# A change to a kernel

A Trainium2 kernel in Tile. Each change is traced through the code before it is run; then its result is given, and at the end why.

## The inputs

From the reference program:

~~~python
kernel_name = 'mk_conv_seq_d2_conv_nchw128_68a323'
~~~

The reference program's inputs, by name, type and shape:

~~~text
x: float32 [4, 128, 128, 128]
L0_conv_ln1_g: float32 [128]
L0_conv_ln1_b: float32 [128]
L0_conv_w_qkv: float32 [128, 384]
L0_conv_w_out: float32 [128, 128]
L0_conv_b_out: float32 [128]
L0_conv_ln2_g: float32 [128]
L0_conv_ln2_b: float32 [128]
L0_conv_w_p0: float32 [128, 256]
L0_conv_b_p0: float32 [256]
L0_conv_dw_k: float32 [256, 1, 5, 5]
L0_conv_bn_g: float32 [256]
L0_conv_bn_b: float32 [256]
L0_conv_w_p2: float32 [256, 128]
L0_conv_b_p2: float32 [128]
L1_conv_w1: float32 [128, 128, 3, 3]
L1_conv_w2: float32 [128, 128, 3, 3]
L1_conv_gamma1: float32 [128]
L1_conv_beta1: float32 [128]
L1_conv_gamma2: float32 [128]
L1_conv_beta2: float32 [128]
~~~

## The kernel

This version passes the check below. Parts that the changes do not touch are left out, as marked.

~~~python
from contextlib import ExitStack, nullcontext
import concourse.bass as bass
import concourse.tile as tile
from concourse import bass_isa, mybir
from concourse.masks import make_identity
from concourse._compat import with_exitstack
F32 = mybir.dt.float32
F8 = mybir.dt.float8e4
AF = mybir.ActivationFunctionType
ALU = mybir.AluOpType
AX = mybir.AxisListType
P = 128
HEADS = 4
HD = P // HEADS
RS = 16
STEP = RS - 2
NR = (P - RS) // STEP + 1
NT = RS * RS
RB = 4
# ... lines 20 to 28 left out
GR = 16
CW = P // 2
KD = 2 * (GR + 4)
NCK = 8
NG = P // GR + 1
UW = 4 * NG * CW - CW
# ... lines 35 to 38 left out
def layers(
# ... lines 40 to 42 left out
    flag: bass.AP,
    x: bass.AP,
    ln1_g: bass.AP,
    ln1_b: bass.AP,
    w_qkv: bass.AP,
    w_out: bass.AP,
    b_out: bass.AP,
    ln2_g: bass.AP,
    ln2_b: bass.AP,
    w_p0: bass.AP,
    b_p0: bass.AP,
    dw_k: bass.AP,
    bn_g: bass.AP,
    bn_b: bass.AP,
    w_p2: bass.AP,
    b_p2: bass.AP,
    w1: bass.AP,
    w2: bass.AP,
    gamma1: bass.AP,
    beta1: bass.AP,
    gamma2: bass.AP,
    beta2: bass.AP,
    out: bass.AP,
):
    nc = tc.nc
    B = x.shape[0]
    PSUM = bass.MemoryType.PSUM
    tag = "s" if safe else "f"
    const = ctx.enter_context(tc.tile_pool(name=f"const_{tag}", bufs=1))
    dram = ctx.enter_context(
        tc.tile_pool(name=f"dram_{tag}", bufs=1, space=bass.MemoryType.DRAM)
    )
    xf_d = [dram.tile([P, P * P], F32, name=f"xf_d{b}") for b in range(B)]
    y2_d = [dram.tile([4 * GR, P, NG, CW], F32, name=f"y2_d{b}") for b in range(B - 1)]
    y2_d.append(dram.tile([4 * GR, NG, P, CW], F32, name=f"y2_d{B - 1}"))
    cv_d = [dram.tile([P // GR, 2 * P, GR * P], F32, name=f"cv_d{b}") for b in range(B - 1)]
    cv_d.append(dram.tile([2 * P, GR * P * P // GR], F32, name=f"cv_d{B - 1}"))
    dw_d = [
        dram.tile([NCK, 2, 2 * n, 3 * 8 * 32], F32, name=f"dw_d{m}") for m, n in enumerate((2 * GR, KD - 2 * GR))
    ]
    pad_d = dram.tile([2 * GR + 3, 7, 2 * P], F32, name="pad_d")
# ... lines 84 to 90 stand in the diff
        used[0] += n
        nc.sync.dma_start(out=t, in_=v.rearrange("(h p) -> p h", p=P))
        return t
    nc.scalar.preload_act_table_set("natural_log_exp_and_others")
    ident = const.tile([P, P], F32, name="ident")
    make_identity(nc, ident)
# ... lines 97 to 102 stand in the diff
    nc.sync.dma_start(out=wqkv, in_=w_qkv)
    g1, b1 = vector(ln1_g, "g1"), vector(ln1_b, "b1")
    wo = const.tile([P, P], F32, name="wo")
    nc.sync.dma_start(out=wo, in_=w_out)
    bo = vector(b_out, "bo")
    g2, b2 = vector(ln2_g, "g2"), vector(ln2_b, "b2")
    wp0 = const.tile([P, 2, P], F32, name="wp0")
    nc.sync.dma_start(out=wp0, in_=w_p0.rearrange("p (h m) -> p h m", h=2))
    bp0 = vector(b_p0, "bp0")
    with (
        tc.tile_pool(name=f"prep_{tag}", bufs=1) as prep,
        tc.tile_pool(name=f"ps_p_{tag}", bufs=1, space=PSUM) as ps_p,
    ):
        center = prep.tile([P, P], F32, name="center")
        nc.vector.tensor_scalar(center, ident, -1.0 / P, None, ALU.add)
        nc.vector.tensor_scalar(wqkv[:, :P], wqkv[:, :P], float(HD) ** -0.5, None, ALU.mult)
        pb = ps_p.tile([P, 8], F32, name="pb")
        nc.tensor.matmul(pb[:, 0:1], wqkv[:, :P], b1, start=True, stop=True)
        nc.vector.tensor_copy(qb, pb[:, 0:1])
        bv = prep.tile([P, 1], F32, name="bv")
        nc.tensor.matmul(pb[:, 1:2], wqkv[:, 2 * P :], b1, start=True, stop=True)
# ... lines 124 to 126 left out
        for h in range(2):
            nc.tensor.matmul(pb[:, 3 + h : 4 + h], wp0[:, h, :], b2, start=True, stop=True)
        nc.vector.tensor_tensor(bp0, pb[:, 3:5], bp0, ALU.add)
        nc.vector.tensor_scalar(wqkv, wqkv, g1, None, ALU.mult)
        nc.vector.tensor_scalar(wp0, wp0, g2, None, ALU.mult)
        for w in (wqkv, wp0.rearrange("p h m -> p (h m)")):
            n = w.shape[1]
# ... lines 134 to 138 left out
    units = [(b, 0, P // GR) for b in range(B - 1)] + [(B - 1, 0, 4), (B - 1, 4, 4)]
    sctx = ctx.enter_context(ExitStack())
    stp = sctx.enter_context(tc.tile_pool(name=f"st0_{tag}", bufs=1))
    st0 = stp.tile([P, NCK, 2, 4, len(units), 6], F32, name="st0")
# ... lines 143 to 147 left out
    U = 2 * RB * P
    pixel_units = [(b, k) for b in range(B) for k in range(NU2)]
    lctx, ld, loaded = ctx.enter_context(ExitStack()), [], {}
    def pixels(k):
        return slice(k * U, (k + 1) * U)
    def load(n, engine=nc.sync):
        b, k = pixel_units[n]
        cv = ld[0].tile([P, 2, U], F32, name="cv")
        src, px = (cv_d[b][k // 2], pixels(k % 2)) if b < B - 1 else (cv_d[b], pixels(k))
        engine.dma_start(out=cv, in_=src.rearrange("(h p) n -> p h n", p=P)[:, :, px])
        loaded[n] = [cv]
    def load_xf(n, engine=nc.sync):
        b, k = pixel_units[n]
        xf = ld[0].tile([P, U], F32, name="xfl")
        if b < B - 1:
            engine.dma_start(out=xf, in_=xf_d[b][:, pixels(k)])
        else:
            engine.dma_start(
# ... lines 166 to 168 left out
        loaded[n].append(xf)
    def first_loads():
        for n in range(2):
            load(n, nc.scalar)
            load_xf(n, nc.scalar)
    with ExitStack() as actx:
        pool = lambda name, bufs, **k: actx.enter_context(
            tc.tile_pool(name=f"{name}_{tag}", bufs=bufs, **k)
# ... lines 177 to 180 left out
        rowp = pool("rowp", 4, space=bass.MemoryType.DRAM)
# ... lines 182 to 185 left out
        pool = lambda name, bufs: bctx.enter_context(tc.tile_pool(name=f"{name}_{tag}", bufs=bufs))
        xp, yp, sums = pool("xp", 2), pool("yp", 2), pool("sums", 1)
        att, attn_t, attn_v = pool("att", 2 if safe else 4), pool("attn_t", 2), pool("attn_v", 2)
        y2t = [[y2p.tile([P, RB, 2, CW], F32, name=f"y2_{h}{n}") for n in range(2)] for h in range(2)]
        ut_ = [up.tile([P, UW], F32, name=f"u{n}") for n in range(3)]
        wt_ = [up.tile([P, 3, 8, 32], F32, name=f"w{n}") for n in range(3)]
        for w in wt_:
            nc.gpsimd.memset(w, 0.0)
        def turned(ring):
            ring.append(ring.pop(0))
            return ring[-1]
        stores = []
        xb, xr, yr, qs, kr, ob = {}, {}, {}, {}, {}, {}
        def scratch(n):
            return turned(ut_)[:, :n]
# ... lines 201 to 203 left out
        def band_matrices():
            held = {}
            def zeros():
                zero = scratch(28 * CW)
# ... lines 208 to 216 left out
            def edge(b, m, n, g):
                nc.gpsimd.dma_start(
                    out=rows_in(b, g, m, n), in_=held["zero"][:, : n * CW].rearrange("p (n x) -> p n x", x=CW)
# ... lines 220 to 231 left out
            def by_outputs(ro):
                for eo in range(2):
                    nc.sync.dma_start(
                        out=band_d[2 * ro + eo].rearrange("s (r e) c -> r s (e c)", e=2),
                        in_=bass.AP(
                            pad_d.tensor,
                            pad_d[GR - 1 - ro, 1 - eo, 0:1].offset,
# ... lines 239 to 241 left out
            def load(c, s):
                by_m = scratch(32 * 64)[:KD].rearrange("p (m c) -> p m c", m=32)
                nc.sync.dma_start(
                    out=by_m, in_=band_d[:, s, :, c : c + 64].rearrange("m p c -> p m c")
                )
                held[c, s] = by_m
            def turn(c, s, half):
                if half == 0:
                    held["c"] = scratch(32 * 64)[:KD]
                by_m, by_c = held[c, s], held["c"]
                nc.vector.tensor_copy(
                    by_c[:, half * 1024 : half * 1024 + 1024].rearrange("p (c m) -> p m c", m=32),
                    by_m[:, :, 32 * half : 32 * half + 32],
                )
                if half:
                    del held[c, s]
                    h, k = divmod(c // 16, NCK)
                    for m, d in enumerate(dw_d):
                        n = d.shape[2] // 2
# ... lines 261 to 269 left out
            def several(*steps):
                def run_all():
                    for s in steps:
                        s()
                return run_all
# ... lines 275 to 277 left out
            edges = [
                (b, 2 * GR * half + m, n, g)
                for b in range(B) for half in range(2)
                for m, n, g in ((0, 4, 0), (4, 4 if b == B - 1 else 28, NG - 1))
            ]
            for ro in range(GR):
                steps.append(several(*each(edge, edges[ro : ro + 1]), lambda ro=ro: by_outputs(ro)))
            steps += [lambda: None, lambda: load(*pieces[0])]
            def clear():
                for t in ut_:
                    nc.gpsimd.memset(t, 0.0)
            for n, p in enumerate(pieces):
                steps.append(
                    several(lambda p=p: turn(*p, 0), *each(load, pieces[n + 1 : n + 2]))
                )
                steps.append(lambda p=p: turn(*p, 1))
            steps.append(clear)
            return steps
        def quantised(n, w):
            q = const.tile([P, 9, P], F8, name=f"wq{n}")
            ks = const.tile([P, 1], F32, name=f"kscale{n}")
            wq.append(q)
            kscale.append(ks)
            held = {}
            def load():
                held["w"] = scratch(9 * P)
                nc.sync.dma_start(out=held["w"], in_=w)
            def largest():
                am = small.tile([P, 1], F32, name="am", bufs=2)
# ... lines 307 to 309 left out
            def spread():
                row = held["row"]
                held["am"] = dev.tile([P, 256], F32, name="rstd")[:, :P]
                nc.sync.dma_start(out=held["am"], in_=bass.AP(row.tensor, row.offset, [[0, P], [1, P]]))
            def scales():
                alpha = held["alpha"] = small.tile([P, 1], F32, name="alpha", bufs=2)
                nc.vector.tensor_reduce(alpha, held["am"], AX.X, ALU.max)
                nc.vector.tensor_scalar(alpha, alpha, 1e-12, None, ALU.add)
                nc.vector.tensor_scalar(ks, alpha, 1.0 / 105.0, None, ALU.mult)
                held["ra"] = small.tile([P, 1], F32, name="ra", bufs=2)
                nc.vector.reciprocal(held["ra"], alpha)
            def clip():
                nc.vector.tensor_scalar(held["w"], held["w"], held["ra"], 1.0, ALU.mult, ALU.min)
            def widen():
                nc.vector.tensor_scalar(held["w"], held["w"], -1.0, 7.0, ALU.max, ALU.mult)
            def to_int():
                nc.vector.tensor_scalar(held["w"], held["w"], ROUND, None, ALU.add)
            def to_f8():
                nc.vector.tensor_scalar(
                    q.rearrange("p t o -> p (t o)"), held["w"], ROUND, None, ALU.subtract, saturate=False
                )
            def clip_all():
# ... lines 332 to 341 stand in the diff
        def normalise(src, n, sel=None):
            held = {}
            w = n // 4
            def squares():
                held["sq"] = sq = work.tile([P, LB * P], F32, name="sq")
                nc.scalar.activation(sq[:, :n], src(), AF.Square)
            def variance():
                ps = ps_m.tile([P, 2, 256], F32, name="pm")
                for m, v in enumerate((src(), held.pop("sq"))):
                    for q in range(4):
                        nc.tensor.matmul(
                            ps[32 * q : 32 * q + 32, m, :w], ones, v[:, q * w : (q + 1) * w],
                            start=True, stop=True,
                        )
                held["rstd"] = rstd = dev.tile([P, 256], F32, name="rstd")
                rstd = rstd[:, :w]
                nc.scalar.activation(rstd, ps[:, 0, :w], AF.Square, scale=1.0 / P)
                nc.vector.scalar_tensor_tensor(
                    ps[:, 1, :w], ps[:, 1, :w], 1.0 / P, rstd, ALU.mult, ALU.max
                )
                nc.vector.tensor_tensor(rstd, ps[:, 1, :w], rstd, ALU.subtract)
            def deviation():
                rstd = held.pop("rstd")[:, :w]
                nc.scalar.activation(rstd, rstd, AF.Ln, bias=eps_t)
                nc.scalar.activation(rstd, rstd, AF.Exp, scale=-0.5)
                if sel is not None:
# ... lines 368 to 371 left out
            def spread():
                if sel is not None:
                    rstd = held.pop("rstd")
                    held["all"] = [ps_m.tile([P, 2, n // 4], F32, name="pm") for _ in range(2)]
                    for q in range(4):
                        nc.tensor.matmul(
                            held["all"][q // 2][:, q % 2], sel[:, q], rstd, start=True, stop=True
# ... lines 379 to 381 left out
                row = held.pop("row")
                held["xn"] = xn = xnp.tile([P, LB * P], F32, name="xn")
                nc.sync.dma_start(
                    out=xn[:, :n].rearrange("p (q w) -> p q w", q=4),
                    in_=bass.AP(row.tensor, row.offset, [[0, P], [256, 4], [1, w]]),
                )
            def scaled():
                xn = held.pop("xn")
                halves = [xn[:, hh * n // 2 : (hh + 1) * n // 2] for hh in range(2)]
                for hh, t in enumerate(halves):
                    by = held["all"][hh].rearrange("p q w -> p (q w)") if sel is not None else t
                    nc.vector.tensor_tensor(t, by, src()[:, hh * n // 2 : (hh + 1) * n // 2], ALU.mult)
                return halves
            return squares, variance, deviation, spread, scaled
        def store(out, in_, engine=nc.sync):
            stores.append((out, in_, engine))
        def flush(n):
            for out, in_, engine in stores[:n]:
                engine.dma_start(out=out, in_=in_)
# ... lines 401 to 407 left out
        def windows(a, n):
            a = a[:, : n * P]
            return bass.AP(a.tensor, a.offset, [a.ap[0], [STEP, NR], [P, n], [1, RS]])
# ... lines 411 to 418 left out
        def row_blocks(t):
            return row_chunks(0 if bands[t][1] == 0 else 2, RS, LB)
# ... lines 421 to 424 left out
        def ln1_begin(t):
            b, i = bands[t]
            qs[t] = yp.tile([P, RS, P], F32, name="q")
            if i:
                nc.gpsimd.tensor_copy(rows_of(qs[t], 0, 2), rows_of(qs[t - 1], RS - 2, 2))
            for held, name in ((yr, "yr"), (kr, "kr")):
                held[t] = yp.tile([P, NR, RS, RS], F32, name=name)
                if i:
                    nc.gpsimd.tensor_copy(
                        held[t][:, :, 0:2, :], held[t - 1][:, :, RS - 2 :, :]
                    )
        def ln1_chunks(t, sel=None):
            chunks = []
            for at, (r, n) in enumerate(row_blocks(t)):
                held = {}
                squares, variance, deviation, spread, scaled = normalise(
                    lambda r=r, n=n: xb[t, r][:, : n * P], n * P, sel
# ... lines 442 to 450 left out
                def project(m, hh, r=r, n=n // 2, held=held):
                    r = r + hh * n
                    pm = ps_m.tile([P, 512], F32, name="pm")
                    product(pm[:, : n * P], wqkv[:, m * P : (m + 1) * P], held["xn"][hh])
                    if m:
                        nc.scalar.copy(kr[t][:, :, r : r + n, :], windows(pm, n))
                    else:
                        nc.scalar.activation(
                            rows_of(qs[t], r, n), pm[:, : n * P], AF.Identity, bias=qb
                        )
                chunks.append(
                    [squares, variance, deviation, spread, second]
                    + [lambda p=project, m=m, hh=hh: p(m, hh) for hh in range(2) for m in range(2)]
                )
            return chunks
# ... lines 466 to 477 stand in the diff
            xr[t, n] = load_rows(rp, "xr", t, *finished(t)[n])
        def post_chunks(t, sel=None):
            b, i = bands[t]
            chunks = []
            for at, (r, n) in enumerate(finished(t)):
                held = {}
                squares, variance, deviation, spread, scaled = normalise(
                    lambda n=n, held=held: held["xf"][:, : n * P], n * P, sel
                )
                def project(hh, r=r, n=n, at=at, held=held):
                    if hh == 0:
                        held["xf"] = xfp.tile([P, LB * P], F32, name="xf")
                    px = slice(hh * n // 2 * P, (hh + 1) * n // 2 * P)
                    pm = ps_m.tile([P, 512], F32, name="pm")
                    po = pm[:, : n // 2 * P]
                    product(po, wo, rows_of(ob[t], r + hh * n // 2, n // 2))
# ... lines 494 to 503 left out
                def p0(h, hh, r=r, n=n // 2, held=held):
# ... lines 505 to 507 left out
                    if t == T - 1 and hh:
# ... lines 509 to 513 left out
                    else:
                        y = y2t[h].pop(0)
                        y2t[h].append(y)
                    by_column = pm[:, : n * P].rearrange("p (r c e) -> p r e c", r=n, e=2)
                    bias, engine = bp0[:, h : h + 1], nc.sync
                    if t == T - 1 and h:
                        engine = nc.scalar
# ... lines 521 to 524 left out
                    for a, z in ((0, cut), (cut, n)):
                        if z > a:
                            g, r0 = divmod(row + 2 + a, GR)
                            store(
                                rows_in(b, g, 2 * (GR * h + r0), 2 * (z - a)),
                                y[:, a:z].rearrange("p r e x -> p (r e) x"),
                                engine,
                            )
                chunks.append(
# ... lines 534 to 537 left out
        def spread(t):
            halves = [t[64 * half + 1 : 64 * half + 64 : 8] for half in range(2)]
# ... lines 540 to 543 left out
        def depthwise(outs, wt, ut, n):
            for j in range(n // 4):
                for s, (a, z) in ((1, (0, CW)), (0, (1, CW)), (2, (0, CW - 1))):
                    for half in range(2):
                        hs = slice(64 * half, 64 * half + 64)
                        for q in range(4):
                            c = 4 * j + q
                            nc.tensor.matmul(
                                outs[half][32 * q : 32 * q + 32, j, :, a:z],
# ... lines 553 to 555 left out
        def fill(t, b, g0, ng, ch, n, first=True, second=True):
            main, _, halves = spread(t)
            parts = [(0, nc.sync, main)] if first else []
            for a, engine, out in parts + [(h, nc.gpsimd, t) for h, t in enumerate(halves) if second]:
                m, g = out.shape[0], g0 + (out is not main)
                src = y2_d[b][2 * GR * a : 2 * GR * a + m]
                if b == B - 1:
                    engine.dma_start(
                        out=out.rearrange("p g c x -> p g (c x)"),
                        in_=src[:, g : g + ng, ch : ch + n, :].rearrange("m g c x -> m g (c x)"),
                    )
                else:
                    src = src[:, ch : ch + n].rearrange("m c g x -> m (c g x)")
                    engine.dma_start(out=out, in_=src[:, CW * g : CW * g + UW])
        def result_of(b, g0, ng, half, ch, nj):
            if b < B - 1:
                return bass.AP(
                    cv_d[b].tensor, cv_d[b][g0, P * half + ch, 0:1].offset, [[CW, P], [2 * P * GR * P, ng], [1, CW]]
                )
            return bass.AP(
                cv_d[b].tensor, cv_d[b][P * half + ch, g0 * CW : g0 * CW + 1].offset,
                [[NBLK // RB * CW, P], [4 * P * P, nj], [1, ng * CW]],
            )
        def conv_steps(n, ahead=2):
            b, g0, ng = units[n]
            nc_ = min(8, 32 // ng)
            nk = NCK if ng == P // GR else NCK // 2
            tiles = [(k, jj, c) for k in range(nk) for jj in range(2) for c in range(0, 8, nc_)]
            steps, U, W = [], {}, {}
            nj = nc_ // 4
            def load(at):
                k, jj, c = tiles[at]
                if c == 0:
                    W[k, jj] = turned(wt_)
                    weights(W[k, jj], k, jj, nc.sync.dma_start)
                if b < B - 1:
                    t = scratch(UW)
                    U[at] = bass.AP(t.tensor, t.offset, [t.ap[0], [CW, ng], [NG * CW, nc_], [1, CW]])
                    fill(t, b, 0, ng, 16 * k + 8 * jj + c, nc_)
                    return
                ut = scratch(ng * nc_ * CW)
                U[at] = ut = ut.rearrange("p (g c x) -> p g c x", g=ng, c=nc_)
                fill(ut, b, g0, ng, 16 * k + 8 * jj + c, nc_)
            def products(at):
                k, jj, c0 = tiles[at]
                ut, wt = U.pop(at), W[k, jj]
                pc = [ps_m.tile([P, nj, ng, CW], F32, name="pm") for _ in range(2)]
                depthwise(pc, wt[:, :, c0:], ut, nc_)
                for half in range(2):
                    cv = cp.tile([P, nj, ng, CW], F32, name="c")
                    nc.scalar.copy(
                        cv.rearrange("p j g x -> p (j g x)"), pc[half].rearrange("p j g x -> p (j g x)")
                    )
                    for j in range(nj):
                        nc.vector.bn_stats(
                            st0[:, k, half, 2 * jj + c0 // 4 + j, n, :], cv[:, j].rearrange("p g x -> p (g x)")
                        )
                    out = result_of(b, g0, ng, half, 16 * k + 8 * jj + c0, nj)
                    store(out, cv.rearrange("p j g x -> p (j g) x" if b < B - 1 else "p j g x -> p j (g x)"))
            def begin():
                for at in range(ahead):
                    load(at)
            steps.append(begin)
            for at in range(len(tiles)):
                def one(at=at):
                    if at + ahead < len(tiles):
                        load(at + ahead)
                    products(at)
                steps.append(one)
            return steps
        def score_banks(at, ng):
            sc = ps_s.tile([P, 2, 2, NT], F32, name=f"sc{at % 2}")
            return [
# ... lines 629 to 635 stand in the diff
            groups = whole[:1]
            for i in range(NCK):
# ... lines 638 to 644 stand in the diff
            def begin(at):
                k, jj, c, ng = tiles[at]
                U[at] = turned(us)[:, : 32 * CW].rearrange("p (g c x) -> p g c x", g=ng, c=32 // ng)
                if c == 0:
# ... lines 649 to 667 stand in the diff
                pc = score_banks(at, ng)
                depthwise(pc, W[k, jj][:, :, c:], U[at], 4 * nj)
# ... lines 670 to 676 stand in the diff
                    pc_ = pc[half].rearrange("p j g x -> p (j g x)")
                    nc.scalar.copy(cv, pc_)
                    for j in range(2):
                        at_, unit = (2 * jj + c // 4, n - 1 + j) if nj == 1 else (2 * jj + j, n)
                        nc.vector.bn_stats(
                            st0[:, k, half, at_, unit, :], pc_[:, 4 * CW * j : 4 * CW * (j + 1)]
                        )
                    (nc.sync, nc.scalar)[half].dma_start(
                        out=result_of(b, P // GR - ng, ng, half, 16 * k + 8 * jj + c, nj),
                        in_=cv.rearrange("p (j n) -> p j n", j=nj),
                    )
            def run_all():
                for at in range(ahead):
                    ng = tiles[at][3]
                    load(at, ng - 1, 1, halo=False)
                    load(at, ng - 2, 2, main=False)
                for at in range(len(tiles)):
                    k, jj, c, ng = tiles[at]
                    step(at)
                    if jj and c == 8 - 32 // ng:
                        chunk_stats(k)
# ... lines 698 to 706 stand in the diff
            def begin():
                ob[t] = op.tile([P, RS, P], F32, name="ob")
            def queries(j, hs, r=0, n=RS):
                return qs[t][hs, r : r + n, j * STEP : j * STEP + RS]
            def region(src, j):
                return src[t][:, j].rearrange("p r c -> p (r c)")
            def values_in(j):
                two = range(j, min(j + 2, NR))
                pv = ps_m.tile([P, 2, 2, P], F32, name="pm")
                for m in range(len(two)):
                    for c in range(2):
                        product(
                            pv[:, m, c, :], region(yr, j + m)[:, c * P : (c + 1) * P], wqkv[:, 2 * P :]
                        )
                v = attn_v.tile([P, 2, 2, P], F32, name="v")
                nc.scalar.copy(v[:, : len(two)], pv[:, : len(two)])
                for m in range(len(two)):
                    S["v", j + m] = v[:, m]
            def scores(j):
                sc = [ps_s.tile([P, 2, 2, NT], F32, name=f"sc{p}") for p in range(2)]
                for kc in range(2):
                    for h in range(HEADS):
                        hs = slice(h * HD, (h + 1) * HD)
                        nc.tensor.matmul(
                            sc[h // 2][:, h % 2, kc, :].rearrange("p (r c) -> p r c", c=RS),
# ... lines 732 to 735 left out
                for p in range(2):
                    pt = att.tile([P, 2, 2, NT], F32, name="pt")
                    nc.scalar.activation(pt, sc[p], AF.Exp)
                    S["pt", j].append(pt)
            def halves(j):
                S["sm", j] = []
                for p in range(2):
# ... lines 743 to 746 left out
                    S["sm", j].append(sm)
            def scores_safe(j):
                S["pt", j] = [att.tile([P, 2, 2, NT], F32, name="pt") for p in range(2)]
                qt = attn_t.tile([P, NT], F32, name="rd")
                nc.vector.tensor_copy(
                    qt.rearrange("p (r c) -> p r c", c=RS), queries(j, slice(0, P))
                )
                for h in range(HEADS):
# ... lines 755 to 772 left out
                    for c in range(2):
                        nc.gpsimd.tensor_scalar(
                            pr[:, c, :], pr[:, c, :], den[:, c : c + 1], 1.0, ALU.mult, ALU.mult
# ... lines 776 to 781 left out
                    nc.scalar.copy(S["pt", j][h // 2][:, h % 2], sc[:, 1])
            def values(j):
                pt, v = S.pop(("pt", j)), S.pop(("v", j))
# ... lines 785 to 792 left out
                if not safe:
                    sm = S.pop(("sm", j))
# ... lines 795 to 799 left out
                o, po_ = ob[t], po[:, 0, :].rearrange("p (r c) -> p r c", c=RS)
                new = o[:, :, j * STEP + 2 if j else 0 : j * STEP + RS]
                part = attn_t.tile([P, RS, 2], F32, name="part")
                if safe:
                    nc.vector.tensor_copy(new, po_[:, :, 2 if j else 0 :])
                    if j:
                        nc.vector.tensor_copy(part, po_[:, :, 0:2])
                else:
                    rd = sums.tile([P, NT], F32, name="rd")
                    nc.vector.reciprocal(rd, po[:, 1, :])
                    rd_ = rd.rearrange("p (r c) -> p r c", c=RS)
                    nc.vector.tensor_tensor(new, po_[:, :, 2 if j else 0 :], rd_[:, :, 2 if j else 0 :], ALU.mult)
                    if j:
                        nc.vector.tensor_tensor(part, po_[:, :, 0:2], rd_[:, :, 0:2], ALU.mult)
                if j:
                    seam = o[:, :, j * STEP : j * STEP + 2]
                    engine = nc.vector if t == T - 1 and j == NR - 1 else nc.gpsimd
                    engine.tensor_tensor(seam, seam, part, ALU.add)
            begin()
# ... lines 819 to 821 left out
        def beside(t, sel=None):
            one = list(early) if t else ln1_chunks(1)
            early[:] = ln1_chunks(t + 2) if t + 2 < T else []
            two = post_chunks(t - 1, sel) if t else []
            had = len(todo)
            if t >= 2:
                b, i = bands[t - 2]
                if i == NR - 1 and b < B - 1:
                    todo.extend(conv_steps(b))
                    share[0] = NR
                elif b == B - 1 and i == 4:
                    todo.extend(conv_steps(B - 1))
            fresh = len(todo) > had
            n = len(todo) // share[0] if fresh else -(-len(todo) // max(share[0], 1))
            if T > t > T - NR:
                n = -(-(len(todo) + (9 if t < T - 3 else 0)) // (T - t))
            conv = [todo.pop(0) for _ in range(n)]
            share[0] -= 1
            a1, a2 = one if one else ([None] * 9,) * 2
            b1, b2 = two if two else ([None] * 11,) * 2
# ... lines 842 to 851 stand in the diff
            x2 = lambda: fetch(t, 1)
            f, left[:] = list(left), b2[7:]
            s1 = early[0][0] if early else None
            plan = [
                ([a1[1]], [], f, [*c[0], a1[2]]),
                ([], [a1[3], *c[1]], [], [a2[0]]),
                ([a2[1]], [a1[4]], b1[:2], [*c[2], a2[2]]),
                ([], [a2[3], *c[3]], [], [b1[2]]),
                ([b1[3]], [a2[4]], [*a1[5:], *b2[:2]], [*c[4], b1[4]]),
                ([], [b1[5], *c[5]], [], [b2[2]]),
                ([b2[3]], [b1[6]], a2[5:], [*c[6], b2[4]]),
                ([], [b2[5], x1, *c[7]], [], []),
                ([], [b2[6], x2], b1[7:], [*c[8], s1]),
            ]
            if t == 0:
                plan[0] = ([], [], [], [*c[0], *a1[:3]])
            if t <= NR:
                left[:] = [*b1[9:], *b2[7:]]
                full = (f[:3], f[3:], b1[:2], b2[:2], a1[5:7], a1[7:], a2[5:7], a2[7:], b1[7:9])
                plan = [(one, two, w, four) for (one, two, three, four), w in zip(plan, full)]
            return plan
        def run(steps):
            for s in steps:
                if s:
                    n = len(stores)
                    s()
                    flush(n)
        T = len(bands)
# ... lines 880 to 889 left out
        wp2 = const.tile([P, 2, P], F32, name="wp2")
# ... lines 891 to 893 left out
        ga2, be2 = vector(gamma2, "ga2"), vector(beta2, "be2")
        with nullcontext() if safe else tc.manual_schedule(engines=MANUAL):
            ln1_begin(0)
            sel = selector(scratch(4 * P))
            for steps in zip(*ln1_chunks(0, sel)):
                run(steps)
            last = None
            for t in range(T):
                flush(len(stores))
                scores, halves, values_in, values = attention(t)
                if t + 1 < T:
                    ln1_begin(t + 1)
                for j, side in enumerate(beside(t)):
                    scores(j)
# ... lines 908 to 919 stand in the diff
                    if j == 0 and t:
                        post_begin(t - 1)
                    run(side[1])
                    if j % 2 == 0:
                        values_in(j)
                    run(side[2])
                    run(side[3])
                    last = lambda j=j, values=values: values(j)
            flush(len(stores))
            bctx.close()
            late = actx.enter_context(tc.tile_pool(name=f"late_{tag}", bufs=1, reuse_waits="tile"))
            ld.append(lctx.enter_context(
                tc.tile_pool(name=f"ld_{tag}", bufs=3, side="right", reuse_waits="tile")
            ))
            assert not todo
# ... lines 935 to 942 stand in the diff
    def affine(mean, var, n, gamma, beta, name):
        rs = const.tile([P, n], F32, name=f"rs{name}")
        nc.vector.tensor_scalar(rs, var, BN_EPS, None, ALU.add)
        nc.gpsimd.tensor_tensor(rs, rs, mhalf[:, :n], ALU.pow)
        scale = const.tile([P, n], F32, name=f"scale{name}")
        nc.vector.tensor_tensor(scale, rs, gamma, ALU.mult)
        shift = const.tile([P, n], F32, name=f"shift{name}")
        nc.vector.tensor_tensor(shift, mean, scale, ALU.mult)
        nc.vector.tensor_tensor(shift, beta, shift, ALU.subtract)
        return scale, shift
    def batchnorm(st, gamma, beta, ks, times, name):
        mv = const.tile([P, 2], F32, name=f"mv{name}")
        ks2 = const.tile([P, 1], F32, name=f"ks2{name}")
        gk = const.tile([P, 2], F32, name=f"gk{name}")
        bt = const.tile([P, 1], F32, name=f"bt{name}")
        at = B * NBLK - 8
        def before():
            nc.vector.tensor_tensor(ks2, ks, ks, ALU.mult)
            for n, sign in enumerate((1.0, -1.0)):
                nc.vector.tensor_scalar(gk[:, n : n + 1], gamma, ks, sign * times, ALU.mult, ALU.mult)
            nc.vector.tensor_scalar(bt, beta, times, None, ALU.mult)
        def most():
            nc.vector.bn_aggr(mv, st[:, :at, :].rearrange("p c s -> p (c s)"))
            half = at * RB * P / 2.0
            for n in range(2):
                e = st[:, at - 1, 3 * n : 3 * n + 3]
                nc.vector.memset(e[:, 0:1], half)
                nc.vector.tensor_copy(e[:, 1:2], mv[:, 0:1])
                nc.vector.tensor_scalar(e[:, 2:3], mv[:, 1:2], half, None, ALU.mult)
        def rest():
            nc.vector.bn_aggr(mv, st[:, at - 1 :, :].rearrange("p c s -> p (c s)"))
            rs = const.tile([P, 1], F32, name=f"rs{name}")
            nc.vector.tensor_scalar(rs, mv[:, 1:2], ks2, BN_EPS, ALU.mult, ALU.add)
            nc.gpsimd.tensor_tensor(rs, rs, mhalf[:, :1], ALU.pow)
            scale = const.tile([P, 2], F32, name=f"scale{name}")
            nc.vector.tensor_scalar(scale, gk, rs, None, ALU.mult)
            shift = const.tile([P, 1], F32, name=f"shift{name}")
            nc.vector.scalar_tensor_tensor(
                shift, mv[:, 0:1], scale[:, 1:2], bt, ALU.mult, ALU.add
            )
            return scale[:, 0:1], shift
        return before, most, rest
    mv0 = const.tile([P, 2, 2], F32, name="mv0")
    with (
        nullcontext() if safe else tc.manual_schedule(engines=MANUAL),
        tc.tile_pool(name=f"bn0_{tag}", bufs=1) as bn0,
        tc.tile_pool(name=f"ps_q_{tag}", bufs=1, space=PSUM) as ps_q,
    ):
# ... lines 991 to 993 left out
        nc.vector.tensor_tensor(sq, mv[:, 0, :], mv[:, 0, :], ALU.mult)
# ... lines 995 to 1000 left out
        nc.vector.tensor_tensor(
            mq[1],
            bass.AP(mq[0].tensor, mq[0].offset, [*mq[0].ap, [0, 4]]),
            bass.AP(quad.tensor, quad.offset, [quad.ap[0], [0, 2 * nk], quad.ap[1]]),
            ALU.mult,
# ... lines 1006 to 1015 left out
        nc.vector.tensor_tensor(sq0, mv0[:, 0, :], mv0[:, 0, :], ALU.mult)
# ... lines 1017 to 1019 left out
    if not safe:
        with (
            tc.tile_pool(name="prep2", bufs=1) as prep,
            tc.tile_pool(name="ps_p2", bufs=1, space=PSUM) as ps_p,
        ):
            sq = prep.tile([P, 2 * P], F32, name="sq")
            nc.vector.tensor_tensor(sq, wqkv[:, : 2 * P], wqkv[:, : 2 * P], ALU.mult)
# ... lines 1027 to 1039 left out
            nc.vector.tensor_tensor(qb2, qb, qb, ALU.mult)
            nc.vector.tensor_scalar(mask, mask, qb2, None, ALU.mult)
# ... lines 1042 to 1044 left out
            nc.vector.tensor_scalar(bound, norm[:, :HEADS], float(P), None, ALU.mult)
            nc.vector.tensor_tensor(bound, pq, bound, ALU.add)
            nc.vector.tensor_tensor(bound, bound, norm[:, HEADS:], ALU.mult)
# ... lines 1048 to 1052 left out
    st1 = const.tile([P, B * NBLK, 6], F32, name="st1")
    st2 = const.tile([P, B * NBLK, 6], F32, name="st2")
    q1p = ctx.enter_context(tc.tile_pool(name="q1p", bufs=1))
# ... lines 1056 to 1062 left out
    units = pixel_units
    convs = units[: -NU2] + [(B - 1, k % NU2) for k in range(1, NU2 + 1)]
# ... lines 1065 to 1090 left out
    def gelu_stage():
        with (
            lctx,
            tc.tile_pool(name="bw", bufs=2, reuse_waits="tile") as bw,
            tc.tile_pool(name="ps_b", bufs=2, space=PSUM, reuse_waits="tile") as ps_b,
            tc.tile_pool(name="ps_c", bufs=2, space=PSUM, reuse_waits="tile") as ps_c,
        ):
            stores = []
            def gelus(n):
                for px in (slice(0, U // 2), slice(U // 2, U)) if n == 0 else (slice(0, U),):
                    cv = loaded[n][0][:, :, px]
                    for h in range(2):
                        nc.scalar.activation(
                            cv[:, h], cv[:, h], AF.Gelu, bias=sh0[:, h : h + 1], scale=sc0[:, h : h + 1]
                        )
                    nc.scalar.activation(cv, cv, AF.Gelu)
            def second_projection(n):
                b, k = units[n]
                cv, xf = loaded.pop(n)
                pb = ps_b.tile([P, 2, RB * P], F32, name="pb")
                for m in range(2):
                    px = slice(m * RB * P, (m + 1) * RB * P)
                    for h in range(2):
                        nc.tensor.matmul(
                            pb[:, m], wp2[:, h, :], cv[:, h, px], start=(h == 0), stop=(h == 1)
                        )
                y = bw.tile([P, U], F32, name="y")
# ... lines 1118 to 1124 left out
                a = bw.tile([P, U], F32, name="a")
                nc.gpsimd.tensor_scalar(a, y, 1.0, 0.0, ALU.min, ALU.max)
                stores.append((id_d[b][:, pixels(k)], y))
                return a
            def quantise(n, a):
                b, k = units[n]
                nc.vector.tensor_scalar(a, a, 15.0, ROUND, ALU.mult, ALU.add)
                to_int(rows_in(b, k), a)
            def keep(b, k, pc):
                c = c1_s[:, pixels(k)] if b == B - 1 else bw.tile([P, U], F32, name="c1")
                nc.scalar.copy(c, pc.rearrange("p h n -> p (h n)"))
                if b < B - 1:
                    stores.append((c1_d[b][:, pixels(k)], c))
# ... lines 1138 to 1140 left out
            for n in range(len(units) + 3):
                if n + 2 < len(units):
                    load(n + 2)
                    load_xf(n + 2)
                while stores:
                    out_, in_ = stores.pop(0)
                    nc.sync.dma_start(out=out_, in_=in_)
                if n + 1 < len(units):
                    gelus(n + 1)
                a = second_projection(n) if n < len(units) else None
                at = n - 2 if n < len(units) - NU2 + 2 else n - 3
                has = at >= 0 and n != len(units) - NU2 + 2
                if has:
                    pc = conv3x3(ps_c, *convs[at], wq[0])
                if a is not None:
# ... lines 1156 to 1159 left out
                if n == len(units) - 1:
# ... lines 1161 to 1163 left out
    def last_stages():
        with (
            tc.tile_pool(name="fp", bufs=3, reuse_waits="tile") as fp,
            tc.tile_pool(name="zp", bufs=4, reuse_waits="tile") as zp,
            tc.tile_pool(name="idp", bufs=8, reuse_waits="tile") as idp,
            tc.tile_pool(name="ps_d", bufs=4, space=PSUM, reuse_waits="tile") as ps_d,
        ):
            firsts, idt = {}, {}
            order = [
# ... lines 1173 to 1175 left out
            def load_first(n):
                b, k = units[n]
                if b == B - 1:
                    firsts[n] = c1_s[:, pixels(k)]
                else:
                    firsts[n] = fp.tile([P, U], F32, name="c1l")
                    nc.sync.dma_start(out=firsts[n], in_=c1_d[b][:, pixels(k)])
            def load_id(at):
                b, k = units[order[at]]
                idt[at] = idp.tile([P, U], F32, name="idt")
# ... lines 1186 to 1189 left out
            for n in range(len(units) + 4):
                if n + 2 < len(units):
# ... lines 1192 to 1194 left out
                if n < len(units):
                    a = firsts.pop(n)
# ... lines 1197 to 1200 left out
                if n >= 4:
# ... lines 1202 to 1204 left out
                    if b == B - 1:
                        nc.scalar.copy(c1_s[:, pixels(k)], pc.rearrange("p h n -> p (h n)"))
                if n < len(units):
                    b, k = units[n]
# ... lines 1209 to 1212 left out
                if n == len(units) - 1:
# ... lines 1214 to 1216 left out
            for at, n in enumerate(order):
                b, k = units[n]
                pc = conv3x3(ps_d, b, k, wq[1]).rearrange("p h n -> p (h n)") if b < B - 1 else c1_s[:, pixels(k)]
                z = zp.tile([P, U], F32, name="z")
                nc.scalar.activation(z, pc, AF.Identity, bias=sh2, scale=sc2)
                nc.vector.tensor_tensor(z, z, idt.pop(at), ALU.add)
                if at + 8 < len(order):
# ... lines 1224 to 1236 left out
def conv_seq_kernel(tc: tile.TileContext, *args: bass.AP):
    nc = tc.nc
    with tc.tile_pool(name="flag", bufs=1) as fp:
# ... lines 1240 to 1250 left out
def kernel(**inputs):
# ... lines 1252 to 1258 left out
    for name in _INS:
        a = _np.asarray(inputs[name])
        if name in ("L1_conv_w1", "L1_conv_w2"):
            o, i = a.shape[:2]
# ... lines 1263 to 1265 left out
        args.append(nc.dram_tensor(f"in_{name}_dram", a.shape, _mybir.dt.from_np(a.dtype), kind="ExternalInput").ap())
    args.append(nc.dram_tensor("out_0_dram", tuple(inputs["x"].shape), _mybir.dt.float32, kind="ExternalOutput").ap())
# ... lines 1268 to 1271 left out
~~~

## The check

Each version is built for the chip and then run in the instruction-level simulator with its race detector on. The run must end, and the outputs must be finite and agree with the reference within bounds. A version can fail by a data race, a semaphore race, a deadlock, NaN or inf, wrong values, a read of memory that it has not written, or a refusal by the build. The simulator fills memory that was never written with NaN and refuses most reads of bytes that still belong to an earlier tile. Tile gives a tile its slot at its first write; tiles of one tag take their slots in the order in which the code first writes them, while other ready work may be reordered; a deadlock over slots is found when the kernel is built. The race detector takes semaphore waits and drains, with what follows from them, as order. Queue order serves between TensorE's matmuls and transposes, except in the row-tile case below; on another engine it does not order a compute instruction's write after an earlier compute instruction's read, whatever the distance. It also counts as data races, when nothing orders them, two engines on one PSUM bank and 32-partition quadrant, reads included; two matmuls from different row tiles of one tiling mode into one bank and quadrant; and two Pool instructions in which different Q7 cores both read or both write the same 16 partitions, the cores being counted from each operand's start partition. A wait on an engine's compute instruction covers its earlier compute instructions. Most reads of SBUF or PSUM bytes last written under another tensor's name are refused, padding included.

## Change 1, to the kernel above

~~~diff
--- before.py
+++ after.py
@@ -84,7 +84,7 @@
     band_d = dram.tile([32, 3, KD, 2 * P], F32, name="band_d")
     c1_d = [dram.tile([P, P * P], F32, name=f"c1_d{b}") for b in range(B - 1)]
     id_d = [dram.tile([P, P * P], F32, name=f"id_d{b}") for b in range(B)]
-    vectors, used = const.tile([P, 25], F32, name="vectors"), [0]
+    vectors, used = const.tile([P, 26], F32, name="vectors"), [0]
     def vector(v, name):
         n = v.shape[0] // P
         t = vectors[:, used[0] : used[0] + n]
@@ -97,6 +97,8 @@
     ones = const.tile([P, HD], F32, name="ones")
     nc.vector.memset(ones, 1.0)
     eps_t, mhalf, qb, quad = vectors[:, 17:18], vectors[:, 18:20], vectors[:, 20:21], vectors[:, 21:25]
+    phalf = vectors[:, 25:26]
+    nc.vector.memset(phalf, 0.5)
     nc.vector.memset(eps_t, LN_EPS)
     nc.vector.memset(mhalf, -0.5)
     wqkv = const.tile([P, 3 * P], F32, name="wqkv")
@@ -332,10 +334,10 @@
                 scales()
                 clip()
             return [load, largest, spread, clip_all, widen, to_int, to_f8]
-        def selector(room):
+        def selector(room, copy=nc.vector.tensor_copy):
             sel = room[:, : 4 * P].rearrange("p (q m) -> p q m", m=P)
             firsts = ident[:, 0:P:32]
-            nc.vector.tensor_copy(
+            copy(
                 sel, bass.AP(firsts.tensor, firsts.offset, [firsts.ap[0], firsts.ap[1], [0, P]])
             )
             return sel
@@ -466,12 +468,19 @@
         def post_begin(t, engine=nc.gpsimd):
             b, i = bands[t]
             rows = RS if i == NR - 1 else STEP
+            def halved(part):
+                if engine is nc.gpsimd:
+                    engine.tensor_scalar(part, part, 0.5, 1.0, ALU.mult, ALU.mult)
+                else:
+                    spread_ = [[0, n] for n in part.shape[1:]]
+                    half = bass.AP(phalf.tensor, phalf.offset, [phalf.ap[0], *spread_])
+                    engine.tensor_tensor(part, part, half, ALU.mult)
             o = ob[t]
             if i:
                 engine.tensor_tensor(o[:, 0:2, :], o[:, 0:2, :], ob[t - 1][:, RS - 2 :, :], ALU.add)
-                engine.tensor_scalar(o[:, 0:2, :], o[:, 0:2, :], 0.5, 1.0, ALU.mult, ALU.mult)
+                halved(o[:, 0:2, :])
             seam = o[:, :rows, STEP : STEP * NR].rearrange("p r (j c) -> p r j c", c=STEP)[:, :, :, 0:2]
-            engine.tensor_scalar(seam, seam, 0.5, 1.0, ALU.mult, ALU.mult)
+            halved(seam)
         def finished(t):
             return row_chunks(0, RS if bands[t][1] == NR - 1 else STEP, LB)
         def fetch(t, n):
@@ -629,7 +638,7 @@
                 sc[:, half].rearrange("p a n -> p (a n)").rearrange("p (j g x) -> p j g x", g=ng, x=CW)
                 for half in range(2)
             ]
-        def conv_rest(n, pool):
+        def conv_rest(n):
             b = B - 1
             whole = [[(NCK // 2 + i // 2, i % 2, c, P // GR) for c in (0, 4)] for i in range(NCK)]
             parts = [[(i // 2, i % 2, 0, P // GR // 2)] for i in range(NCK)]
@@ -638,7 +647,7 @@
                 groups += whole[i + 1 : i + 2] + parts[i : i + 1]
             tiles = [item for group in groups for item in group]
             ahead = 7
-            U, W, done = {}, {}, []
+            U, W, done, late = {}, {}, [], {}
             def load(at, g, m, main=True, halo=True):
                 k, jj, c, ng = tiles[at]
                 fill(U[at][:, g : g + m], b, P // GR - ng + g, m, 16 * k + 8 * jj + c, 32 // ng, main, halo)
@@ -649,19 +658,22 @@
                     W[k, jj] = turned(ws)
                     weights(W[k, jj], k, jj, nc.gpsimd.dma_start)
             us, ws = list(ut_), list(wt_)
-            us += [pool.tile([P, 32 * CW], F32, name=f"ur{n_}") for n_ in range(3)]
-            us.append(op.tile([P, RS, P], F32, name="ob").rearrange("p r c -> p (r c)"))
-            ws += [pool.tile([P, 3, 8, 32], F32, name=f"wr{n_}") for n_ in range(3)]
-            for at in range(ahead):
-                if at >= len(ut_):
-                    nc.gpsimd.memset(us[0], 0.0)
-                if tiles[at][2] == 0 and len(W) >= len(wt_):
-                    nc.gpsimd.memset(ws[0], 0.0)
+            def first(at):
                 begin(at)
                 load(at, 0, tiles[at][3] - 1, halo=False)
                 load(at, 0, tiles[at][3] - 2, main=False)
-            for t in ws[: len(ws) - len(W)]:
-                nc.gpsimd.memset(t, 0.0)
+            def more(pool):
+                late["pool"] = pool
+                us[:0] = [pool.tile([P, 32 * CW], F32, name=f"ur{n_}") for n_ in range(3)]
+                us.insert(3, op.tile([P, RS, P], F32, name="ob").rearrange("p r c -> p (r c)"))
+                ws[:0] = fresh = [pool.tile([P, 3, 8, 32], F32, name=f"wr{n_}") for n_ in range(3)]
+                for at in range(len(ut_), ahead):
+                    nc.gpsimd.memset(us[0], 0.0)
+                    if tiles[at][2] == 0:
+                        nc.gpsimd.memset(fresh.pop(0), 0.0)
+                    first(at)
+                for t in fresh:
+                    nc.gpsimd.memset(t, 0.0)
             def step(at):
                 k, jj, c, ng = tiles[at]
                 nj = 8 // ng
@@ -670,7 +682,7 @@
                 done.append(U.pop(at))
                 for half in range(2):
                     if at < len(tiles) - 3:
-                        cv = pool.tile([P, 8 * CW], F32, name="cr", bufs=7)
+                        cv = late["pool"].tile([P, 8 * CW], F32, name="cr", bufs=7)
                     else:
                         spent = done[at - 3].rearrange("p g c x -> p (g c x)")
                         cv = spent[:, half * 8 * CW : (half + 1) * 8 * CW]
@@ -698,9 +710,9 @@
                     if at + ahead < len(tiles):
                         begin(at + ahead)
                         load(at + ahead, 0, tiles[at + ahead][3])
-                warm = pool.tile([P, 1], F32, name="warm")
+                warm = late["pool"].tile([P, 1], F32, name="warm")
                 nc.scalar.activation(warm, eps_t, AF.Gelu)
-            return run_all
+            return first, more, run_all
         def attention(t):
             b, i = bands[t]
             S = {}
@@ -842,10 +854,12 @@
             if t == T:
                 return [
                     *b1[:2], *b2[:2], b1[2], b1[3], b2[2], b2[3], b1[4], b2[4],
-                    b1[5], b2[5], b1[6], *b1[7:], b2[6], *b2[7:],
+                    b1[5], b1[6], b2[5], b2[6], *b1[7:], *b2[7:],
                 ]
             c = [[] for _ in range(NR)]
             order = (1, 5, 7, 3, 8, 4, 6, 2, 0) if fresh else (1, 5, 3, 7, 8, 4, 6, 2, 0)
+            if t == T - 1:
+                order = (1, 5, 3, 7, 4, 6, 2, 0)
             for j in sorted(order[: len(conv)]):
                 c[j] = [conv.pop(0)]
             x1 = lambda: fetch(t, 0)
@@ -908,12 +922,15 @@
                     if last:
                         last()
                     if t == T - 1 and j == NR - 1:
+                        first, more, rest = conv_rest(len(units) - 1)
+                        for at in range(len(ut_)):
+                            first(at)
                         halves(j)
                         values_in(j)
                         run([*side[2][:2], side[1][1]])
                         values(j)
                         post_begin(t, nc.vector)
-                        run([side[1][0], *side[2][2:], *side[3]])
+                        run([side[1][0], *side[2][2:]])
                         break
                     run(side[0])
                     halves(j)
@@ -935,8 +952,8 @@
             run(left)
             left.clear()
             flush(len(stores))
-            rest = conv_rest(len(units) - 1, late)
-            run(beside(T, selector(late.tile([P, 4 * P], F32, name="sel"))))
+            more(late)
+            run(beside(T, selector(late.tile([P, 4 * P], F32, name="sel"), nc.scalar.copy)))
             flush(len(stores))
             first_loads()
             rest()
~~~

### Trace

1. Hunks in order.
- `vectors` grows from 25 to 26 columns, and `phalf` (column 25) is memset to 0.5.
- `selector` takes a `copy` argument.
- `post_begin` halves through `halved`: Pool keeps `tensor_scalar`, and VectorE uses `tensor_tensor` against a step-0 view of `phalf`.
- `conv_rest` loses its `pool` argument and splits into `first`, `more` and `run_all`. This touches the rings `us`/`ws`, the `late` tags `ur*`, `wr*`, `cr`, `warm`, and one `ob` slot.
- The list for t == T swaps b1[6] with b2[5] and moves b2[6] ahead of b1[7:].
- `order` has 8 entries at t == T-1.
- At the last j of T-1, `first(0..2)` runs before `halves(j)`, and `side[3]` is no longer run.
- After `left`, `more(late)` runs and the selector copies on ScalarE.

2. `phalf`. `nc.vector.memset(phalf, 0.5)` precedes every use. The columns taken by name run 17, 18:20, 20, 21:25, so 25:26 is free and inside 26. The operand is fp32 in SBUF and starts in the same quadrant as `part`, so the VectorE rule on two SBUF inputs in different quadrants is not touched. `spread_` gives one step-0 dim per free dim: two for `o[:, 0:2, :]`, three for `seam`. The values equal the old multiply by 0.5. No fault.

3. Does the 8-entry `order` drop a convolution step, as `for j in sorted(order[: len(conv)])` would with 9 steps? NR = (128-16)//14+1 = 9. A `conv_steps` with ng = 8 has 1+32 = 33 steps; the last unit's half with ng = 4 has 1+8 = 9. The last 33 arrive at t = T-8. n = ceil(42/8) = 6 leaves 27, ceil(36/7) = 6 leaves 21, then 5, 5, 5 leave 16, 11, 6. At T-3 nine more make 15, and 5, 5, 5 leave 10, 5, 0. So `conv` has 5 steps at T-1, placed at j = 1, 3, 4, 5, 7. Nothing is dropped, and `assert not todo` holds.

4. Dropped `side[3]` at j = 8: plan[8] gives `[*c[8], s1]`. c[8] is empty by step 3, and `early` is empty at T-1, so s1 is None. Nothing is lost.

5. The rings. tiles begins (4,0,0,8), (4,0,4,8), (4,1,0,8), (4,1,4,8), (0,0,0,4), (5,0,0,8), (5,0,4,8). `first(0..2)` turns `us` three times, back to its starting order, and `ws` twice (at 0 and 2). `more` puts ur0, ur1, ur2, ob in front. at = 3 memsets and takes ur0; at = 4 takes ur1 and memsets then takes wr0; at = 5 takes ur2 and wr1; at = 6 takes ob. `fresh` still holds wr2, which is cleared last. `ws[:0] = fresh = [...]` copies into `ws`, so `fresh.pop` leaves `ws` alone. Six weight slots and seven inputs rotate as before. By step 3 the last convolution products are issued at j = 7, before `first` rewrites `ut_` and `wt_`. The rings close.

6. Which DRAM bytes do the early loads read, and who has written them by then? `first` runs `load(at, 0, tiles[at][3] - 1, halo=False)`. For at = 0, ng = 8, so this is `fill(..., b, 0, 7, 64, 4, True, False)`, whose main part reads `src[:, g : g + ng, ch : ch + n, :]` with g = 0 and 7 groups: groups 0 to 6 of `y2_d[B-1]`. at = 1 and 2 read the same groups on other channels.

7. Rows in group 6. The writer places a row by `g, r0 = divmod(row + 2 + a, GR)` with GR = 16. Group 6 is therefore rows 94 to 109. A band starts every STEP = 14 rows and `finished` gives 14 rows for all but the last band, so band 7 owns rows 98 to 111. Rows 98 to 109 are r0 = 4 to 15 of group 6. The line computing `row` is left out; the 14-row step and the two pad rows set by `edges` (m = 0, n = 4) fit this mapping.

8. When does band 7 store? Its post steps are `post_chunks(t - 1, sel)` in `beside(T-1)`, giving b1 and b2. Each has 11 entries, and the four `p0` calls with `store` are [7:]. plan[8] holds b1[7:] in `side[2]`, and `left[:] = [*b2[7:]]` holds the others. Even b2[6], the scaling feeding b2[7:], is `side[1][0]` of j = 8.

9. At j = 8 the new code runs `first(at)` for at = 0..2, then `halves`, `values_in`, `run([*side[2][:2], side[1][1]])`, `values`, `post_begin`, `run([side[1][0], *side[2][2:]])`; `run(left)` comes after the loop. Every store of rows 98 to 109 is thus later in the program than the three main loads. Could Tile put the stores first? A dependency follows trace order: load then store is a write after a read, so the store is made to wait for the load.

10. Is there a later reload? For tiles 0 to 6 `run_all` loads only `load(at, ng - 1, 1, halo=False)` (group 7) and `load(at, ng - 2, 2, main=False)` (halo of output groups 6 and 7). Main slot 6 of tiles 0 to 2 is never refreshed. In the removed form the same loads came after `run(left)`, when band 7 was complete.

11. The early halo loads: `load(at, 0, 6, main=False)` reads the first rows of groups 1 to 6, up to row 97, which belong to band 6 and were stored earlier, its last steps being `f` in plan[0]. Only the main load is early.

12. What do those bytes hold? `y2_d` has bufs=1 and one tile per name; its printed writers are `edge` (groups 0 and 8) and the `p0` stores. Channels 64 to 67 and on of group 6, r0 = 4 to 15, are unwritten, hence NaN-filled. Those bytes go through `depthwise` into `bn_stats` and `cv`.

13. Remaining places. The t == T list still runs each chunk's `spread` before its `scaled`, and b1's pair of `pm` tiles is now consumed sooner. `nc.scalar.copy` of the selector reads and writes SBUF, legal on ScalarE. `late["pool"]` is set in `more` before `run_all` uses it. None of these fails.

14. Forecast: the three prefetches moved ahead of band 7's stores read never-written rows 98 to 109 of `y2_d[B-1]`, on every schedule. The fault is met first as a read of unwritten memory; if it is reported downstream it would show as NaN. No other fault ranks with it.

Verdict before the run: it reads memory that it has not written, or goes out of bounds (chance of passing: 5 in 100).

### Result

The version produced NaN or inf.

~~~text
NonfiniteError: y2_d3_71 has 12288 nan elements, 10.714285714285714%
~~~

## Trying a fix

Steps 6 to 12 found it. The message's 12288 NaN are 48 rows of `y2_d3_71`'s first dim (2 halves, r0 = 4 to 15, 2 rows each) times 4 channels times 64 columns; 10.714 per cent is that over 64 * 7 * 4 * 64 = 114688, one main load.

~~~diff
--- before.py
+++ after.py
@@ -661,8 +661,10 @@
             def first(at):
                 begin(at)
-                load(at, 0, tiles[at][3] - 1, halo=False)
+                load(at, 0, tiles[at][3] - 1 - (at < len(ut_)), halo=False)
                 load(at, 0, tiles[at][3] - 2, main=False)
             def more(pool):
                 late["pool"] = pool
+                for at in range(len(ut_)):
+                    load(at, tiles[at][3] - 2, 1, halo=False)
                 us[:0] = [pool.tile([P, 32 * CW], F32, name=f"ur{n_}") for n_ in range(3)]
                 us.insert(3, op.tile([P, RS, P], F32, name="ob").rearrange("p r c -> p (r c)"))
~~~

Tiles 0 to 2 now prefetch main groups 0 to 5, rows up to 93, which bands 0 to 6 have stored. `more` adds group 6 after `run(left)` and `flush`, when band 7 is complete; `run_all` still adds group 7, so each of the eight groups is loaded once. No tile or ring turn is added. What remains is a second fault the NaN hid; that seems less likely than a pass. Chance of passing: 86 in 100.

The patched version passed the check.

The pass confirms that the early read of main group 6 was the fault, and no second one showed; the patched version was not run on a chip. The patch cures it: the bytes are now read after band 7's stores. It gives up only group 6's early start for tiles 0 to 2, and keeps the early halo loads. Tiles 3 to 6 need no mending, since `more` loads them after `run(left)`.

## Why change 1 failed

The rule is program order: Tile makes a store wait for an earlier load of the same bytes, so a load written before its producer's store can never see that store's data. Before the change the loads stood after `run(left)` and `flush(len(stores))`, which protected them. A chip would be harmed as well: the convolution would use whatever DRAM held (not run). The code decides the order; the NaN fill comes from the checker.

The trace in hindsight. Steps 6 to 10 decided it, and they hold. The counts of step 3 and the ring turns of step 5 recount correctly. Only "rotate as before" in step 5 is not exact for the weights: the third slot of `wt_` used to be taken third and is now taken sixth, after `wr0` to `wr2`, which does no harm. Step 11 holds too: the patched version keeps the early halo loads as they were and passes. Step 7 leaned on the left-out line for `row`, and steps 8 and 13 on the left-out list in `chunks.append`; the message bears out steps 7 and 8, and the patched version, which keeps the same list for t == T, bears out step 13. Step 14 named the fault but put a refused read first and NaN second; the check reported NaN in `y2_d` itself.

To carry over. When a change moves a prefetch earlier, map each group it reads to the band that stores it, and check that those stores precede the load in program order. A later load of the same group, before its use, would mend the values, but the check would still report NaN at an early read of bytes never written.
